# A change to a kernel

A Trainium2 kernel in raw Bass. Each change is traced through the code before it is run; then its result is given, and at the end why.

## The inputs

The reference program's inputs, by name, type and shape:

~~~text
L0_attn_a_x: float32 [4, 1024, 512]
L0_attn_a_Wqkv: float32 [512, 1536]
L0_attn_a_bqkv: float32 [1536]
L0_attn_a_Wo: float32 [512, 512]
L0_attn_a_bo: float32 [512]
L0_attn_b_W_in: float32 [5152, 512]
L0_attn_b_conv_w: float32 [4608, 1, 4]
L0_attn_b_conv_b: float32 [4608]
L0_attn_b_z_bias: float32 [512]
L0_attn_b_D: float32 [32]
L0_attn_b_W_out: float32 [512, 512]
L0_ffn_Wr: float32 [512, 8]
L0_ffn_br: float32 [8]
L0_ffn_Wd: float32 [8, 512, 16]
L0_ffn_bd: float32 [8, 16]
L0_ffn_Wu: float32 [8, 16, 512]
L0_ffn_bu: float32 [8, 512]
~~~

## The kernel

This version passes the check below. Parts that the changes do not touch are left out, as marked.

~~~python
from contextlib import ExitStack
import concourse.bass as bass
from concourse import mybir
F32 = mybir.dt.float32
F32R = mybir.dt.float32r
BF16 = mybir.dt.bfloat16
ALU = mybir.AluOpType
ACT = mybir.ActivationFunctionType
AX = mybir.AxisListType
P = 128
NB = 4
L = 1024
D = 512
TT = L // P
HALF = TT // 2
KT = D // P
HB = 512
HEADS, HS = 16, 32
GROUPS = HEADS * HS // P
# ... lines 20 to 42 left out
def span(u):
    c, s = ORDER[u]
    t0 = max(c * HB, s * P)
# ... lines 46 to 56 left out
E, R = 8, 16
# ... lines 58 to 65 left out
TAPS = 4
# ... lines 67 to 77 left out
        self.sem, self.per = sem, per
    def wait(self, eng, n, k):
        eng.wait_ge(self.sem, n * self.per + (k + 1))
class Chain:
    def __init__(self, eng, sem, per, n):
        self.eng, self.sem, self.per, self.n, self.k = eng, sem, per, n, 0
# ... lines 84 to 86 left out
    def wait(self):
        self.eng.wait_ge(self.sem, self.n * self.per + self.k)
# ... lines 89 to 91 left out
    def end(self):
# ... lines 93 to 98 left out
def hybrid_layer(nc, x, Wqkv, bqkv, Wo, bo, W_in, conv_w, conv_b, z_bias, Dskip, W_out,
                 Wr, br, Wd, bd, Wu, bu, out):
    with ExitStack() as ctx:
        def sb(name, shape, dt=F32, at=ctx):
            return at.enter_context(nc.sbuf_tensor(name, shape, dt))
        def sem(name):
            return ctx.enter_context(nc.semaphore(name))
        def signal(name, per):
            return Signal(sem(name), per)
        in_dram = nc.dram_tensor("in_t", (CONV_TILES + KT, P, KT * P), F32, kind="Internal").ap()
        wout_dram = nc.dram_tensor("wout_t", (P, KT * D), F32, kind="Internal").ap()
        grid_dram = nc.dram_tensor("grid_t", (CROWS, 2 * L), F32, kind="Internal").ap()
        cum_dram = nc.dram_tensor("cum_t", (PAIRS, 4, 2 * NC, P), F32, kind="Internal").ap()
        ed_dram = nc.dram_tensor("ed_t", (NH, NC, P), F32, kind="Internal").ap()
        X = sb("X", [P, TT, D])
        with ExitStack() as c2:
            more_rows = sb("more_rows", [P, 2, KT, D], at=c2)
        uh = sb("uh", [P, KT, L], F32R)
        ul = sb("ul", [P, KT, L], F32R)
# ... lines 118 to 129 stand in the diff
        mask_ts = sb("mask_ts", [P, P], BF16)
        mask_st = sb("mask_st", [P, P], BF16)
        tri = sb("tri", [P, P])
        after = sb("after", [P, P], F32R)
        onesr = sb("onesr", [P, P], F32R)
        ones = sb("ones", [P, P])
        before = sb("before", [P, E, E])
        halfs = sb("halfs", [P, TT])
        headof = sb("headof", [P, 2])
        bqk = sb("bqk", [P, 2 * GROUPS])
        bvb = sb("bvb", [P, D])
        bob = sb("bob", [P, D])
# ... lines 142 to 147 left out
        wu = sb("wu", [P, D])
        bu3 = sb("bu3", [3 * E, D], F32R)
# ... lines 150 to 153 left out
        xh = sb("xh", [P, 2, D])
        sl = [sb(f"sl{i}", [CROWS, P], F32R) for i in range(2)]
        ps = ctx.enter_context(nc.psum_tensor("ps", [P, 8, HB], F32))
# ... lines 157 to 166 left out
        s_pre_ca = sem("s_pre_ca")
        s_pre_cd = sem("s_pre_cd")
        s_pre_tr = sem("s_pre_tr")
        s_pre_small = sem("s_pre_small")
        s_pre_low = sem("s_pre_low")
# ... lines 172 to 178 stand in the diff
        s_wv = sem("s_wv")
# ... lines 180 to 185 stand in the diff
        ln_var = signal("ln_var", 2)
        ln_rstd = signal("ln_rstd", 2)
        ln_xh = signal("ln_xh", TT)
        ln_tp = signal("ln_tp", TT)
        ln_hi = signal("ln_hi", TT)
# ... lines 191 to 196 left out
        qkw_hi = signal("qkw_hi", 1)
        qkw_lo = signal("qkw_lo", 1)
        pj = signal("pj", 4)
        pj_hi = signal("pj_hi", 4)
# ... lines 201 to 206 left out
        m_act = signal("m_act", 1)
        st_pe = signal("st_pe", 12)
        ex = signal("ex", 12)
        pv = signal("pv", 12)
        o_copied = signal("o_copied", 2)
        o_rec = signal("o_rec", 2)
        o_scaled = [signal(f"o_scaled{c}", 1) for c in range(2)]
# ... lines 214 to 216 left out
        g_exp = signal("g_exp", 2)
        g_w = signal("g_w", 2)
        t_pe = signal("t_pe", TT)
        t_act = signal("t_act", TT)
# ... lines 221 to 224 left out
        sp_act = signal("sp_act", 3)
        a_dve = signal("a_dve", 1)
        dc_pe = signal("dc_pe", 1)
        dc_act = signal("dc_act", 1)
        xzw_hi = signal("xzw_hi", 2 * KT)
        xzw_lo = signal("xzw_lo", 2 * KT)
        s_xz = [sem(f"s_xz{i}") for i in range(2)]
        xz_pe = signal("xz_pe", 8)
        xz_act = signal("xz_act", 8)
        xz_dve = signal("xz_dve", 4)
        xt_pe = signal("xt_pe", KT)
        xt_act = signal("xt_act", KT)
        bcw_hi = signal("bcw_hi", 1)
        bcw_lo = signal("bcw_lo", 1)
        s_bc = [sem(f"s_bc{i}") for i in range(2)]
        cp_pool = signal("cp_pool", 1)
        bc_pe = signal("bc_pe", 2)
        bc_act = signal("bc_act", 2)
        bc_dve = signal("bc_dve", 2)
        xd_pool = signal("xd_pool", 1)
# ... lines 245 to 254 left out
        xp_pool = signal("xp_pool", 1)
        sel_pool = signal("sel_pool", 4)
        st_pool = signal("st_pool", 1)
# ... lines 258 to 278 left out
        s_grain = sem("s_grain")
        s_gate = sem("s_gate")
        s_kone = sem("s_kone")
        s_bias = sem("s_bias")
        s_zero = sem("s_zero")
        gate = signal("gate", KT)
# ... lines 285 to 293 stand in the diff
        def start(eng, name):
            for s in SIGNALS_OF[name]:
                eng.sem_inc(s.sem, 1)
        with ExitStack() as c:
            tiles = sb("tiles", [P, 2, KT, KT * P], at=c)
            arow = sb("arow", [NH, D], at=c)
            sb("pre_room", [P, (205824 - 136192 - NH * 64) // 4], at=c)
            afterf = sb("afterf", [P, P], at=c)
            wdf = sb("wdf", [P, KT, ZC], at=c)
            buf = sb("buf", [3 * E, D], at=c)
            bul = sb("bul", [3 * E, D], F32R, at=c)
            stair = sb("stair", [STAIRS, P], at=c)
            sb("pre_room2", [P, 1392], at=c)
# ... lines 307 to 317 stand in the diff
            with ExitStack() as c2:
                wv = sb("wv", [P, 2, KT, D], F32R, at=c2)
            PR = sb("PR", [P, 4, 2, HB], at=c)
            EV[0][1] = sb("EV01", [P, L], F32R, at=c)
            EV[1] = [sb(f"EV1{i}", [P, L], F32R, at=c) for i in range(2)]
            QS = sb("QS", [STACK + 1, HOMES, L], F32R, at=c)
            KS = sb("KS", [STACK + 1, HOMES, L], F32R, at=c)
            mneg = sb("mneg", [P, 2, TT], at=c)
            mrow = sb("mrow", [2 * TT, P], F32R, at=c)
        with ExitStack() as c:
# ... lines 328 to 344 left out
        with ExitStack() as c:
            with ExitStack() as c2:
                xT = sb("xT", [P, KT, L], at=c2)
                zs = sb("zs", [P, KT, L], at=c2)
            gh = sb("gh", [P, KT, L], F32R, at=c)
            gl = sb("gl", [P, KT, L], F32R, at=c)
            Xtok = sb("Xtok", [P, NC, D], at=c)
            with ExitStack() as c2:
                a_raw = sb("a_raw", [P, NC, NH], at=c2)
                a_abs = sb("a_abs", [P, NC, NH], at=c2)
                a_f = sb("a_f", [P, NC, NH], at=c2)
                ah = sb("ah", [P, NC, NH], F32R, at=c2)
                al = sb("al", [P, NC, NH], F32R, at=c2)
                a_up = sb("a_up", [P, NC, NH], at=c2)
                a_1 = sb("a_1", [P, NC, 2, PAIRS], at=c2)
# ... lines 360 to 389 left out
        def stack(eng, pair, hh, which=(0, 1)):
            j = (2 * pair + hh) % 4
            for w in which:
                for r, part in enumerate(((0, 1, 0), (0, 0, 1))[w]):
                    eng.dma_start((QS, KS)[w][r * HS:(r + 1) * HS, home(pair, hh), :].bitcast(F32),
                                  EV[w][part][j * HS:(j + 1) * HS, :].bitcast(F32)).then_inc(s_stack[pair % 2][hh], 16)
        @block.sync
        def _(sp):
            def load(dst, src, s=s_load):
                sp.dma_start(dst, src, allow_slow_non_contiguous=True).then_inc(s, 16)
            sp.sem_inc(s_ysave, 64)
# ... lines 401 to 405 left out
            def group_weights(g):
                for w in range(2):
                    sp.dma_start(win_raw[:, 0, w, 1],
                                 Wqkv[:, bass.ds(g * P + w * D, P)].rearrange("(k p) n -> p k n", p=P)).then_inc(s_qkw, 16)
            def value_weights():
                sp.dma_start(wv_raw[:, 1], Wqkv[:, 2 * D:3 * D].rearrange("(k p) n -> p k n", p=P)).then_inc(s_wv, 16)
# ... lines 412 to 418 left out
            load(bqk[:, :], bqkv[0:2 * D].rearrange("(t p) -> p t", p=P))
# ... lines 420 to 422 left out
            load(bvb[:, :], bqkv[2 * D:3 * D].partition_broadcast(P))
# ... lines 424 to 446 left out
            sp.wait_ge(s_pre_act, KT)
            sp.dma_start(wout_dram, wo[:, :, :].rearrange("p k n -> p (k n)")).then_inc(s_pre_st, 16)
            for m in range(KT):
                for h in range(P // HD):
                    load(dsk[h * HD:(h + 1) * HD, m:m + 1],
# ... lines 452 to 458 stand in the diff
                    sp.dma_start(wo[:, :, :], Wo.rearrange("(k p) n -> p k n", p=P)).then_inc(s_wo, 16)
                    pj_lo.wait(sp, b * 4, first_at(1))
                    for hh in range(2):
                        stack(sp, 0, hh, (0,))
                    pj.wait(sp, b * 4, 4)
                    for hh in range(2):
                        sp.wait_ge(s_stack[0][hh], b * (4 * 96) + 96)
                    sp.sem_inc(s_tick, 1)
# ... lines 467 to 469 left out
                    for g in range(GROUPS - 1):
# ... lines 471 to 474 left out
                        if g < GROUPS - 2:
                            pj.wait(sp, b * 4 + g + 1, 4)
                            sp.sem_inc(s_tick, 1)
# ... lines 478 to 481 left out
                    def xz_weights(t):
                        r = (0 if t % 2 else Z_TILE) + t // 2
                        sp.dma_start(win_raw[:, t % 2, 0, 1].rearrange("p k n -> p (k n)"), in_dram[r]).then_inc(s_xz[t % 2], 16)
# ... lines 485 to 487 left out
                    def store_decays():
                        cm_low.wait(sp, b, 1)
                        for c4 in range(4):
                            for h in range(2):
                                rows_ = slice(c4 * NH + h * PAIRS, c4 * NH + (h + 1) * PAIRS)
# ... lines 493 to 495 left out
                        for c4 in range(4):
                            for h in range(2):
                                rows_ = slice(c4 * NH + h * PAIRS, c4 * NH + (h + 1) * PAIRS)
# ... lines 499 to 508 left out
                    def pair_decay(j, par):
                        two = bass.ds(j * 2, 2)
                        for c4 in range(4):
                            for h in range(2):
                                at = c4 * 32 + h * HD
                                src = ed_dram[bass.ds(j * 2 + h, 1), :, :].rearrange("h (e f) t -> h f e t", f=4)[:, c4]
                                sp.dma_start(edec[at:at + HD, par, :, :],
# ... lines 516 to 524 stand in the diff
                    for t in range(2, 2 * KT):
                        xz_pe.wait(sp, b, t - 1)
                        xz_weights(t)
                        if t == 2:
                            for par in range(2):
                                sp.dma_start(sg[par][:, :].bitcast(F32), grid_dram).then_inc(s_grid, 16)
# ... lines 531 to 542 left out
                    def save_y(j, q):
                        if q == 0:
                            gate.wait(sp, b, m_)
                            sp.sem_inc(s_tick, 1)
# ... lines 547 to 550 left out
                    for last in (False, True):
                        with (sp.Fori(0, KT - 1) if not last else ExitStack()) as i:
                            m_ = KT - 1 if last else i
                            for q in range(4):
                                j = m_ * 4 + q
                                if not last:
                                    bcw_lo.wait(sp, b * PAIRS + j + 2, 1)
                                    sp.sem_inc(s_tick, 1)
# ... lines 559 to 565 left out
                                if last and q == 3:
                                    xp_pool.wait(sp, b * PAIRS + j, 1)
# ... lines 568 to 571 left out
                    sp.wait_ge(s_ysave, b * (PAIRS * 64) + (PAIRS * 64 + 64))
                    w_pe.wait(sp, b * 2 + 1, TT)
                    sp.sem_inc(s_tick, 1)
                    group_weights(0)
                    load_tokens(b if end else b + 1)
                    sp.sem_inc(s_tick, 1)
# ... lines 578 to 586 stand in the diff
        def _(pe):
            start(pe, "tensor")
            pe.wait_ge(s_ident, 2)
            for n in range(ROW_TILES):
                pe.wait_ge(s_pre_in[n % ROW_BUFS], (n // ROW_BUFS + 1) * 16)
                if n >= 2:
# ... lines 593 to 615 left out
            def three(dst, hi_l, lo_l, hi_r, lo_r, first, last):
                pe.matmul(dst, hi_l, hi_r, start=first, stop=False)
                pe.matmul(dst, hi_l, lo_r, start=False, stop=False)
                return pe.matmul(dst, lo_l, hi_r, start=False, stop=last)
# ... lines 620 to 633 left out
            def experts(n, f):
# ... lines 635 to 642 left out
                for t in range(TT + 1):
                    if t < TT:
                        if t % HALF == 0:
                            g_w.wait(pe, f, t // HALF + 1)
                        if t >= 2:
                            t_act.wait(pe, f, t - 1)
                        pe.transpose(ps[:, t % 2, 0:P], hg[:, t, :], ident[:, :])
                        pe.transpose(ps[0:3 * E, t % 2, P:2 * P], w3[:, t, :].bitcast(F32), ident[:, :]).then_inc(t_pe.sem, 1)
                    if t >= 1:
                        q = t - 1
                        t_act.wait(pe, f, q + 1)
# ... lines 654 to 674 left out
            with pe.Fori(0, NB) as b:
                def value_part(t, k):
                    if k == 0:
                        if t == 0:
                            wv_lo.wait(pe, b, 1)
# ... lines 680 to 692 left out
                def project(g, ch, first=False):
                    w, c = ch // 2, ch % 2
                    if ch == 0:
                        qkw_lo.wait(pe, b * 4 + g, 1)
                    elif not first:
                        pj_lo.wait(pe, b * 4 + g, ch)
                    cols = slice(c * HB, (c + 1) * HB)
# ... lines 700 to 728 left out
                def group_scores_a(p, pair, j):
                    tiles = MAX_GROUPS[j]
                    if j in (0, 4):
                        pe.wait_ge(s_stack[pair % 2][j // 4], (b * 4 + pair // 2) * 96 + 96)
# ... lines 733 to 738 left out
                def scores_b(p, pair, units):
                    for u in units:
                        c, s, t0, n = span(u)
                        if u == 0:
                            pe.wait_ge(s_mrow[pair % 2], b * (MROWS * 16) + mrow_count(pair) * 16)
                            if pair == 1:
                                pe.wait_ge(s_kone, b * 2 + 2)
                        ex.wait(pe, p, max(u - 1, 0))
                        if s * P >= c * HB:
                            for hh in range(2):
                                pe.matmul(ps[:, score_bank(u) + hh, 0:P], identb[:, :], mask_st[:, :], start=True, stop=False, skip_group_check=True)
                    for u in units:
                        c, s, t0, n = span(u)
                        for hh in range(2):
                            i = pe.matmul(ps[:, score_bank(u) + hh, 0:n], KS[:, home(pair, hh), s * P:(s + 1) * P],
                                          QS[:, home(pair, hh), t0:t0 + n], start=s * P < c * HB, stop=True, skip_group_check=True)
                        i.then_inc(st_pe.sem, 1)
                def weigh(p, g, hf, u):
                    c, s, t0, n = span(u)
                    at = t0 - c * HB
                    ex.wait(pe, p, u + 1)
                    if s == 0:
                        o_copied.wait(pe, p, c)
# ... lines 762 to 770 left out
                def keep_awake(bank):
                    for _ in range(4):
                        pe.matmul(ps[:, bank, :], onesr[:, :], uh[:, 0, 0:HB], start=True, stop=True)
# ... lines 774 to 804 left out
                scores_b(b * 8, 0, (0,))
                scores_b(b * 8, 0, (1,))
                v_done.wait(pe, b, TT)
                pe.sem_inc(s_tick, 1)
                for g in range(GROUPS):
                    for hf in range(2):
                        p = b * 8 + g * 2 + hf
                        pair = g * 2 + hf
                        ahead = (g, hf) != (GROUPS - 1, 1)
# ... lines 814 to 820 stand in the diff
                                for j in FILLING[k][1:]:
                                    group_scores_a(p + 1, pair + 1, j)
                            if k == SESSIONS - 1 and ahead:
                                turn_maxima(p + 1)
                            for u in WEIGHED[k]:
# ... lines 826 to 836 stand in the diff
                    return slice((c % 4) * 32, (c % 4 + 1) * 32), slice((c // 4) * P, (c // 4 + 1) * P)
                def decay_logits(t, tok):
                    if t >= 2:
                        al_dve.wait(pe, b, t - 1)
                    for k in range(KT):
                        i = three(ps[:, 2 + t % 2, 0:WIN], uh[:, k, tok], ul[:, k, tok],
# ... lines 843 to 852 left out
                def sums():
                    cm_dve.wait(pe, b, 1)
                    for k, src in enumerate((a_1, a_2)):
                        for c in range(NC):
                            rows_, cols = quarter(c)
                            i = pe.matmul(ps[rows_, 7, cols.start + k * 2 * P:cols.stop + k * 2 * P], src[:, c, :, :].rearrange("p h j -> p (h j)"), tri[:, :],
                                          start=True, stop=True)
                    i.then_inc(cm_pe.sem, 1)
                def turn_x(t):
                    xz_dve.wait(pe, b, t + 1)
                    if t >= 1:
                        xt_act.wait(pe, b, t)
                    else:
                        dc_act.wait(pe, b, 1)
# ... lines 867 to 871 left out
                for t in range(2 * KT):
                    xzw_lo.wait(pe, b, t + 1)
                    if t == 3:
                        al_dve.wait(pe, b, TT)
                    if t % 2 == 0 and t >= 2:
                        xz_act.wait(pe, b, t - 1)
# ... lines 878 to 900 left out
                def mix(n, par, ahead, occ):
# ... lines 902 to 939 left out
                    xd_pool.wait(pe, n, 1)
                    for c in range(NC):
                        rows_, cols = quarter(c)
# ... lines 943 to 956 left out
                    st_pool.wait(pe, n, 1)
                    for c in range(NC):
                        rows_, cols = quarter(c)
# ... lines 960 to 962 left out
                    xp_pool.wait(pe, n, 1)
                    for c in range(NC):
                        rows_, cols = quarter(c)
# ... lines 966 to 974 left out
                xt_act.wait(pe, b, KT)
                pe.sem_inc(s_tick, 1)
# ... lines 977 to 988 left out
        def _(act):
            start(act, "scalar")
            for n in range(ROW_TILES):
# ... lines 992 to 994 left out
                for r in range(2):
                    act.wait_ge(s_pre_pe, n * KT + r + 1)
                    act.copy(tiles[:, par, r, :], ps[:, par * KT + r, :]).then_inc(s_pre_ca, 1)
# ... lines 998 to 1001 left out
            act.copy(bu3[:, :], buf[:, :]).then_inc(s_pre_small, 1)
            act.copy(wdr[:, :, 0:ZC], wdf[:, :, :]).then_inc(s_pre_small, 1)
            for k in range(KT):
                act.wait_ge(s_pre_tr, k + 1)
                act.copy(wo[:, k, :], ps[:, k, :]).then_inc(s_pre_act, 1)
            act.wait_ge(s_pre_tr, KT + 1)
            act.copy(waw[:, :, 0:NH], ps[:, 4, 0:KT * NH].rearrange("p (k n) -> p k n", k=KT)).then_inc(s_pre_small, 1)
            def turn(n, tiles=range(TT)):
                for t in tiles:
                    ln_tp.wait(act, n, t + 1)
                    act.copy(uh[:, :, t * P:(t + 1) * P],
                             ps[:, t % 2, :].rearrange("p (k n) -> p k n", k=KT)).then_inc(ln_hi.sem, 1)
            def experts(n, f, meanwhile=None):
                def exponentials(h):
                    hs = slice(h * HALF, (h + 1) * HALF)
                    g_in.wait(act, f, h + 1)
                    act.activation(gex[:, hs, :], ge_[:, hs, :], ACT.Exp).then_inc(g_exp.sem, 1)
# ... lines 1019 to 1023 left out
                for t in range(TT):
# ... lines 1025 to 1030 left out
                    act.copy(w3T[:, t % 2, :], ps[0:3 * E, t % 2, P:2 * P]).then_inc(t_act.sem, 1)
            def group_hi(n):
                act.wait_ge(s_qkw, n * 32 + 32)
                act.copy(win[:, 0, :, 0], win_raw[:, 0, :, 1]).then_inc(qkw_hi.sem, 1)
            def wout_split():
                bcw_lo.wait(act, b * PAIRS + PAIRS - 1, 1)
                act.wait_ge(s_wout, b * 16 + 16)
                act.copy(woh[:, :, :], wout_raw).then_inc(wout_hi.sem, 1)
            def pair_hi(n, par, occ):
                act.wait_ge(s_bc[par], occ * 32 + 32)
                act.copy(win[:, par, :, 0], raw[:, par]).then_inc(bcw_hi.sem, 1)
            def value_hi(n):
                act.wait_ge(s_wv, n * 16 + 16)
                for k in range(KT):
                    act.copy(wv[:, 0, k, :], wv_raw[:, 1, k, :]).then_inc(wv_hi.sem, 1)
            value_hi(0)
            group_hi(0)
            with act.Fori(0, NB) as b:
                def project_hi(g, ch, first):
# ... lines 1050 to 1054 left out
                    pj.wait(act, b * 4 + g, first_at(ch) if first else ch + 1)
                    act.sem_inc(s_tick, 1)
                    act.activation(EV[w][0][:, c * HB:(c + 1) * HB], ps[:, 4 + ch if first else 7, :], ACT.Identity,
                                   bias=bqk[:, g + w * GROUPS:g + w * GROUPS + 1]).then_inc(pj_hi.sem, 1)
                def maxima(p, pair):
                    m_pe.wait(act, p, 1)
                    if pair > 0:
                        act.wait_ge(s_mrow[1 - pair % 2], b * (MROWS * 16) + mrow_count(pair - 1) * 16)
                    act.copy(mrow[:, :], ps[0:2 * TT, 0, 0:P]).then_inc(m_act.sem, 1)
                    m_act.wait(act, p, 1)
                    first = home(pair, 0)
                    if mrow_parts(pair) == 1:
                        act.dma_start(QS[STACK:STACK + 1, first:first + 2, :].bitcast(F32), mrow[:, :].bitcast(F32)).then_inc(s_mrow[pair % 2], 16)
                    else:
                        for hh in range(2):
                            act.dma_start(QS[STACK:STACK + 1, home(pair, hh), :].bitcast(F32), mrow[hh * TT:(hh + 1) * TT, :].bitcast(F32)).then_inc(s_mrow[pair % 2], 16)
# ... lines 1071 to 1083 left out
                def exponentials(p, u):
                    n = span(u)[3]
                    st_pe.wait(act, p, u + 1)
                    act.activation(PR[:, u % 4, :, 0:n], ps[:, score_bank(u):score_bank(u) + 2, 0:n], ACT.Exp, scale=SCALE).then_inc(ex.sem, 1)
                def take(p, g, hf, c):
                    pv.wait(act, p, 4 if c == 0 else 12)
                    o_scaled[c].wait(act, b * 4 + g, 0)
                    if g + hf + c == 0:
                        act.wait_ge(s_bias, b + 1)
                    mine, other = slice(hf * 64, (hf + 1) * 64), slice((1 - hf) * 64, (2 - hf) * 64)
                    act.copy(den[mine, c, :], ps[other, 6, :])
# ... lines 1095 to 1105 stand in the diff
                                if u < UNITS:
                                    exponentials(p, u)
                            if hf == 0 and g < GROUPS - 1 and k < 4:
                                project_hi(g + 1, k, False)
                            if k == 1:
# ... lines 1111 to 1120 stand in the diff
                    act.wait_ge(s_xz[t % 2], (b * 4 + (t // 2 + 1)) * 16)
                    act.copy(win[:, t % 2, 0, 0], win_raw[:, t % 2, 0, 1]).then_inc(xzw_hi.sem, 1)
                for t in range(2):
                    xz_hi(t)
                turn(b * 4 + 2)
                al_dve.wait(act, b, TT)
                act.activation(a_abs[:, :, :], a_raw[:, :, :], ACT.Abs).then_inc(sp_act.sem, 1)
                sp_act.wait(act, b, 1)
                act.activation(a_abs[:, :, :], a_abs[:, :, :], ACT.Exp, scale=-1.0).then_inc(sp_act.sem, 1)
                sp_act.wait(act, b, 2)
                act.activation(a_abs[:, :, :], a_abs[:, :, :], ACT.Ln, bias=1.0).then_inc(sp_act.sem, 1)
                def wide(bank):
                    return ps[:, bank:bank + 2, :].rearrange("p a c -> p (a c)")
                def tokens_of_x(m):
                    xt_pe.wait(act, b, m + 1)
                    act.copy(Xtok[:, :, m * P:(m + 1) * P],
                             wide(6).rearrange("p (c n) -> p c n", c=NC)).then_inc(xt_act.sem, 1)
                for t in range(2 * KT):
# ... lines 1139 to 1143 left out
                    if t % 2:
                        act.activation(xT[:, m, :], wide(XZ_BANK[t]), ACT.Identity, scale=conv[:, m, TAPS - 1:TAPS],
                                       bias=conv[:, m, TAPS:TAPS + 1]).then_inc(xz_act.sem, 1)
                    else:
                        act.activation(zs[:, m, :], wide(XZ_BANK[t]), ACT.Silu, bias=zb[:, m:m + 1]).then_inc(xz_act.sem, 1)
                    if t == 1:
                        dc_pe.wait(act, b, 1)
                        act.activation(dec[:, :, :].rearrange("p c h -> p (c h)"), ps[:, 6, 0:NC * NH], ACT.Exp)
                        act.activation(etot[:, :, :].rearrange("p c h -> p (c h)"), ps[:, 6, WIN:WIN + NC * NH], ACT.Exp).then_inc(dc_act.sem, 1)
                        cm_pe.wait(act, b, 1)
                        act.copy(cums[:, 0, :], ps[:, 7, 0:2 * P])
                        act.copy(cums[:, 2, :], ps[:, 7, 2 * P:4 * P])
                        act.copy(cum2[:, :], ps[:, 7, 2 * P:4 * P]).then_inc(cm_act.sem, 1)
# ... lines 1157 to 1162 left out
                def tap(n, par, w):
                    if w == 0:
                        cp_pool.wait(act, n, 1)
                    bc_pe.wait(act, n, w + 1)
                    act.activation((Bt, Ct)[w][:, par, :], wide(2 * w), ACT.Identity, scale=cpt[:, par, w, TAPS - 1:TAPS],
                                   bias=cpt[:, par, w, TAPS:TAPS + 1]).then_inc(bc_act.sem, 1)
                def mix(n, par, ahead, later):
                    for a in range(2):
                        bt_pe.wait(act, n, a + 1)
                        act.copy(BT[:, a * 4:(a + 1) * 4, :], ps[:, 4 + 3 * a, :].rearrange("p (c n) -> p c n", c=4)).then_inc(bt_act.sem, 1)
# ... lines 1173 to 1179 left out
                    act.copy(dS[:, :, :].rearrange("p a t -> p (a t)"), ps[:, 4, 0:2 * P]).then_inc(ds_act.sem, 1)
# ... lines 1181 to 1209 left out
        def _(dve):
# ... lines 1211 to 1218 left out
            def tile_stats(n, t, src):
                dve.bn_stats(stats[:, t, :], src[:, t, :]).then_inc(s_stats, 1)
                if t % HALF == HALF - 1:
                    h = t // HALF
                    dve.wait_ge(s_stats, n * TT + (t + 1))
                    dve.sem_inc(s_tick, 1)
# ... lines 1225 to 1231 left out
            def lo(n, t):
                ln_hi.wait(dve, n, t + 1)
                tok = slice(t * P, (t + 1) * P)
                dve.tensor_tensor(ul[:, :, tok], ps[:, t % 2, :].rearrange("p (k n) -> p k n", k=KT),
                                  uh[:, :, tok].bitcast(F32), ALU.subtract).then_inc(ln_lo.sem, 1)
            def center(n, t, src):
                if t % HALF == 0:
                    ln_rstd.wait(dve, n, t // HALF + 1)
                if t >= 2:
                    ln_tp.wait(dve, n, t - 1)
                dve.tensor_scalar(xh[:, t % 2, :], src[:, t, :], mv[:, t, 0:1], rstd[:, t:t + 1],
                                  ALU.subtract, ALU.mult).then_inc(ln_xh.sem, 1)
# ... lines 1244 to 1268 left out
            def experts(n, f, stats_of, last_added, src=X, loaded=None):
# ... lines 1270 to 1275 left out
                def gate_logits(h):
                    ts = half(h)
                    lg = zf[:, ts, ER:ZC]
                    z_dve.wait(dve, f, (h + 1) * HALF)
                    ch.link(dve.tensor_reduce(gmx[:, ts], lg, AX.X, ALU.max))
                    dve.tensor_tensor(ge_[:, ts, :], lg, bc(gmx[:, ts], 2, E), ALU.subtract).then_inc(g_in.sem, 1)
                def gate_shares(h):
                    ts = half(h)
                    g_exp.wait(dve, f, h + 1)
# ... lines 1285 to 1327 left out
            def pair_lo(n, par):
                bcw_hi.wait(dve, n, 1)
                dve.tensor_tensor(win[:, par, :, 1], raw[:, par], win[:, par, :, 0].bitcast(F32),
                                  ALU.subtract).then_inc(bcw_lo.sem, 1)
            def loaded(b, t):
                dve.wait_ge(s_x[t], b * 16 + 16)
                dve.sem_inc(s_tick, 1)
# ... lines 1335 to 1343 left out
            dve.tensor_tensor(bul[:, :], buf[:, :], bu3[:, :].bitcast(F32), ALU.subtract).then_inc(s_pre_bul, 1)
            dve.wait_ge(s_pre_small, 2)
            dve.tensor_tensor(wdr[:, :, ZC:2 * ZC], wdf[:, :, :], wdr[:, :, 0:ZC].bitcast(F32), ALU.subtract).then_inc(s_pre_low, 1)
            dve.wait_ge(s_pre_small, 3)
            dve.tensor_tensor(waw[:, :, NH:2 * NH], ps[:, 4, 0:KT * NH].rearrange("p (k n) -> p k n", k=KT),
                              waw[:, :, 0:NH].bitcast(F32), ALU.subtract).then_inc(s_pre_low, 1)
            with dve.Fori(0, NB) as b:
# ... lines 1351 to 1356 left out
                def project_lo(g, ch, first):
                    w, c = ch // 2, ch % 2
                    cols = slice(c * HB, (c + 1) * HB)
                    pj_hi.wait(dve, b * 4 + g, first_at(ch) if first else ch + 1)
                    dve.scalar_tensor_tensor(EV[w][1][:, cols], ps[:, 4 + ch if first else 7, :],
                                             bqk[:, g + w * GROUPS:g + w * GROUPS + 1],
                                             EV[w][0][:, cols].bitcast(F32), ALU.add, ALU.subtract).then_inc(pj_lo.sem, 1)
                def behind(t):
                    if t < 2:
                        value(t)
                    elif t == 4:
                        project_lo(0, 0, True)
                    elif t == 5:
                        project_lo(0, 2, True)
# ... lines 1371 to 1373 left out
                project_lo(0, 1, True)
                project_lo(0, 3, True)
# ... lines 1376 to 1385 left out
                def invert(g, c, q):
                    if q == 0:
                        o_copied.wait(dve, b * 8 + g * 2 + 1, c + 1)
# ... lines 1389 to 1397 left out
                for g in range(GROUPS):
                    for hf in range(2):
                        p = b * 8 + g * 2 + hf
                        ahead = (g, hf) != (GROUPS - 1, 1)
                        for k in range(SESSIONS):
                            quarters = [(g - back, c, q) for back, c, q in QUARTERS[hf][k] if g >= back]
                            for i, j in enumerate(FILLING[k]):
                                if ahead:
                                    group_maxima(p + 1, j)
# ... lines 1407 to 1414 stand in the diff
                invert(GROUPS - 1, 0, 3)
                for q in range(4):
                    invert(GROUPS - 1, 1, q)
                dve.wait_ge(s_bias, b + 1)
                add_tiles(b * 2, w_pe, w_add, 0, b * 4 + 1, X)
                experts(b * 4 + 1, b * 2, b * 4 + 2, lambda: w_add.wait(dve, b * 2, TT))
# ... lines 1421 to 1426 left out
                sp_act.wait(dve, b, 3)
                dve.tensor_scalar(a_raw[:, :, :], a_raw[:, :, :], 0.0, -1.0, ALU.max, ALU.mult).then_inc(s_ma, 1)
                dve.wait_ge(s_ma, b * 3 + 1)
                dve.tensor_tensor(a_f[:, :, :], a_raw[:, :, :], a_abs[:, :, :], ALU.subtract).then_inc(s_ma, 1)
# ... lines 1431 to 1433 left out
                dve.tensor_tensor(al[:, :, :], a_f[:, :, :], ah[:, :, :].bitcast(F32), ALU.subtract).then_inc(a_dve.sem, 1)
# ... lines 1435 to 1440 left out
                dve.tensor_tensor(a_2[:, :, :, :], by_pair(a_f), a_1[:, :, :, :], ALU.subtract).then_inc(cm_dve.sem, 1)
                def taps(dst, src, par_of, ticks, sig):
                    for k in range(1, TAPS):
                        i = dve.scalar_tensor_tensor(dst[:, k:L], src[:, 0:L - k], par_of(TAPS - 1 - k),
                                                     dst[:, k:L], ALU.mult, ALU.add)
# ... lines 1446 to 1448 left out
                def low_sums():
                    cm_act.wait(dve, b, 1)
                    dve.tensor_tensor(cums[:, 1, :], ps[:, 7, 0:2 * P], cums[:, 0, :].bitcast(F32), ALU.subtract)
                    dve.tensor_tensor(cums[:, 3, :], cum2[:, :], cums[:, 2, :].bitcast(F32), ALU.subtract).then_inc(cm_low.sem, 1)
                    dve.tensor_tensor(edx[:, :], ps[:, 7, 0:2 * P], cum2[:, :], ALU.add).then_inc(ed_in.sem, 1)
                ch = Chain(dve, s_xzc, 8, b)
                for m in range(KT):
                    xz_act.wait(dve, b, 2 * m + 2)
# ... lines 1457 to 1460 left out
                def conv_tap(n, par, w, k):
                    if k == 1:
                        bc_act.wait(dve, n, w + 1)
                    else:
                        dve.wait_ge(s_bcc[w], n * 2 + (k - 1))
                    dst, at = (Bt, Ct)[w], TAPS - 1 - k
                    dve.scalar_tensor_tensor(dst[:, par, k:L], wide(2 * w)[:, 0:L - k], cpt[:, par, w, at:at + 1],
                                             dst[:, par, k:L], ALU.mult, ALU.add).then_inc(
# ... lines 1469 to 1472 left out
                def mix(n, par, occ, ahead, later):
                    def masked(q):
                        g_pe.wait(dve, n, q // 2 + 1)
                        sel_pool.wait(dve, n, q + 1)
# ... lines 1477 to 1482 left out
                    xp_pool.wait(dve, n, 1)
# ... lines 1484 to 1507 left out
                def gate_tile(m, n):
# ... lines 1509 to 1518 left out
                    dve.sem_inc(s_tick, 1)
                    dve.tensor_copy(tile(gh), zm).then_inc(s_gate, 1)
                    dve.wait_ge(s_gate, at + 3)
                    dve.tensor_tensor(tile(gl), zm, tile(gh).bitcast(F32), ALU.subtract).then_inc(gate.sem, 1)
                for last in (False, True):
                    with (dve.Fori(0, KT - 1) if not last else ExitStack()) as i_:
                        m = KT - 1 if last else i_
                        for q in range(4):
                            n = b * PAIRS + m * 4 + q
                            mix(n, q % 2, b * 8 + m * 2 + q // 2, not (last and q == 3), not (last and q >= 2))
                            if last and q == 2:
                                wout_hi.wait(dve, b, 1)
                                dve.tensor_tensor(wol, wout_raw, woh[:, :, :].bitcast(F32), ALU.subtract).then_inc(wout_lo.sem, 1)
# ... lines 1532 to 1535 left out
        def _(pool):
# ... lines 1537 to 1580 left out
            def until(sig, n, k):
                sig.wait(pool, n, k)
                pool.sem_inc(s_tick, 1)
            def inverse_roots(n, halves=(0, 1)):
                for h in halves:
                    until(ln_var, n, h + 1)
                    hs = slice(h * HALF, (h + 1) * HALF)
                    pool.tensor_tensor(rstd[:, hs], veps[:, hs], halfs[:, hs], ALU.pow).then_inc(ln_rstd.sem, 1)
            def lo_in_place(hi, lo, raw):
                return pool.tensor_tensor(lo, raw, hi.bitcast(F32), ALU.subtract)
            def group_lo(n):
                until(qkw_hi, n, 1)
                lo_in_place(win[:, 0, :, 0], win[:, 0, :, 1], win_raw[:, 0, :, 1]).then_inc(qkw_lo.sem, 1)
            def value_lo(n):
                for k in range(KT):
                    until(wv_hi, n, k + 1)
                    i = lo_in_place(wv[:, 0, k, :], wv[:, 1, k, :], wv_raw[:, 1, k, :])
                i.then_inc(wv_lo.sem, 1)
# ... lines 1599 to 1601 left out
            with pool.Fori(0, NB) as b:
                inverse_roots(b * 4, (1,))
                until(ln_rstd, b * 4, 2)
                until(qkw_lo, b * 4, 1)
                pool.wait_ge(s_pre_st, 16 * 3)
                pool.sem_inc(s_tick, 1)
                for i, homes in enumerate((slice(0, 2), slice(2, HOMES))):
                    pool.memset(KS[STACK:STACK + 1, homes, :].bitcast(F32), 1.0).then_inc(s_kone, 1)
                    pool.wait_ge(s_kone, b * 2 + i + 1)
# ... lines 1611 to 1617 stand in the diff
                    pool.wait_ge(s_bias, b + 1)
                    pool.sem_inc(s_tick, 1)
# ... lines 1620 to 1626 stand in the diff
                    for c in range(2):
                        until(o_rec, b * 4 + g, c + 1)
# ... lines 1629 to 1634 stand in the diff
                for t in range(2 * KT):
                    until(xzw_hi, b, t + 1)
                    lo_in_place(win[:, t % 2, 0, 0], win[:, t % 2, 0, 1], win_raw[:, t % 2, 0, 1]).then_inc(xzw_lo.sem, 1)
                until(bcw_hi, b * PAIRS, 1)
                lo_in_place(win[:, 0, :, 0], win[:, 0, :, 1], raw[:, 0]).then_inc(bcw_lo.sem, 1)
                pool.memset(XP[:, :, :, :, :], 0.0)
                pool.memset(SB_[:, :, :, :], 0.0)
                until(dc_act, b, 1)
                pool.memset(etot[:, 0, :], 0.0).then_inc(s_zero, 1)
                pool.wait_ge(s_zero, b + 1)
                pool.sem_inc(s_tick, 1)
                def taps_of(n, j, par):
                    pool.tensor_copy(cpt[:, par, 0, :], conv[:, bass.ds(j + KT, 1), :].rearrange("p a k -> p (a k)"))
                    pool.tensor_copy(cpt[:, par, 1, :], conv[:, bass.ds(j + KT + PAIRS, 1), :].rearrange("p a k -> p (a k)")
                                     ).then_inc(cp_pool.sem, 1)
                def mix(n, j, par):
                    two = bass.ds(j * 2, 2)
                    until(ds_pe, n, 0)
                    pool.tensor_tensor(xd[:, :, :, :], Xtok[:, :, bass.ds(j * 2 * HD, 2 * HD)].rearrange("p c (h q) -> p c h q", h=2),
                                       bc(dec[:, :, two], 3, HD), ALU.mult).then_inc(xd_pool.sem, 1)
                    def keep(q):
                        until(seg_act, n, q + 1)
                        v = LM[:, q, :].rearrange("p (c t) -> p c t", t=P)
                        pool.affine_select(out=v, in_=v, compare_op=ALU.is_ge, fill=0.0, base=0,
                                           pattern=[[0, 4], [1, P]], channel_multiplier=-1).then_inc(sel_pool.sem, 1)
                    until(ya_pe, n, 0)
                    for h in range(2):
                        pool.tensor_copy(XP[:, :, h, h, :], Xtok[:, :, bass.ds(j * 2 * HD + h * HD, HD)])
                    pool.tensor_copy(E0[:, :, :, :], bc(etot[:, :, two].rearrange("p c h -> p h c"), 2, HD)).then_inc(xp_pool.sem, 1)
                    keep(0)
                    keep(1)
                    until(scan, n, 1)
# ... lines 1667 to 1669 left out
                    i.then_inc(st_pool.sem, 1)
# ... lines 1671 to 1673 left out
                until(xt_act, b, KT)
# ... lines 1675 to 1708 left out
~~~

## The check

Each version is built for the chip and then run in the instruction-level simulator with its race detector on. The run must end, and the outputs must be finite and agree with the reference within bounds. A version can fail by a data race, a semaphore race, a deadlock, NaN or inf, wrong values, a read of memory that it has not written, or a refusal by the build. The simulator fills memory that was never written with NaN and refuses most reads of bytes that still belong to an earlier tile.

## Change 1, to the kernel above

~~~diff
--- before.py
+++ after.py
@@ -118,12 +118,15 @@
         with ExitStack() as c2:
             wo = sb("wo", [P, KT, D], at=c2)
         with ExitStack() as c2:
+            wo_low = sb("wo_low", [P, KT, D], F32R, at=c2)
+        with ExitStack() as c2:
             raw = sb("raw", [P, 2, 2, KT, P], at=c2)
         woh = sb("woh", [P, KT, D], F32R)
         with ExitStack() as c2:
             win_raw = sb("win_raw", [P, 2, 2, 2, KT, P], at=c2)
         win = sb("win", [P, 2, 2, 2, KT, P], F32R)
         wout_raw = win_raw[:, 0].rearrange("p w s k n -> p (w s k n)").rearrange("p (k d) -> p k d", k=KT)
+        wo_high = win[:, 1].rearrange("p w s k n -> p (w s k n)").rearrange("p (k d) -> p k d", k=KT)
         wol = win[:, 0].rearrange("p w s k n -> p (w s k n)").rearrange("p (k d) -> p k d", k=KT)
         ident = sb("ident", [P, P])
         identb = sb("identb", [P, P], BF16)
@@ -172,7 +175,7 @@
         s_late = sem("s_late")
         s_tick = sem("s_tick")
         s_x = [sem(f"s_x{t}") for t in range(TT)]
-        s_out = [sem(f"s_out{t}") for t in range(TT)]
+        s_out = [sem(f"s_out{h}") for h in range(2)]
         s_stats = sem("s_stats")
         s_aggr = sem("s_aggr")
         s_gates = sem("s_gates")
@@ -180,6 +183,10 @@
         wv_hi = signal("wv_hi", KT)
         wv_lo = signal("wv_lo", 1)
         s_wo = sem("s_wo")
+        wo_hi = signal("wo_hi", 1)
+        wo_lo = signal("wo_lo", 1)
+        ot_hi = signal("ot_hi", 2)
+        ot_lo = [signal(f"ot_lo{c}", 1) for c in range(2)]
         s_wout = sem("s_wout")
         wout_hi = signal("wout_hi", 1)
         wout_lo = signal("wout_lo", 1)
@@ -285,9 +292,9 @@
         SIGNALS_OF = {
             "vector": [wout_lo, bcw_lo, ln_var, ln_xh, ln_lo, v_done, w_add, pj_lo, a_max, o_rec, z_dve, g_in, g_w, u_add,
                        al_dve, a_dve, cm_dve, cm_low, ed_in, xz_dve, bc_dve, scan, m_dve, y_mid, y_dve, gate],
-            "scalar": [o_copied, wout_hi, wv_hi, qkw_hi, xzw_hi, bcw_hi, ln_hi, pj_hi, m_act, ex, g_exp, t_act, sp_act, dc_act, xz_act, xt_act, bc_act,
+            "scalar": [wo_hi, ot_hi, o_copied, wout_hi, wv_hi, qkw_hi, xzw_hi, bcw_hi, ln_hi, pj_hi, m_act, ex, g_exp, t_act, sp_act, dc_act, xz_act, xt_act, bc_act,
                        bt_act, cm_act, ed_act, ds_act, dt_act, seg_act],
-            "gpsimd": [wv_lo, qkw_lo, xzw_lo, ln_rstd, *o_scaled, cp_pool, xd_pool, xp_pool, sel_pool, st_pool],
+            "gpsimd": [wo_lo, *ot_lo, wv_lo, qkw_lo, xzw_lo, ln_rstd, *o_scaled, cp_pool, xd_pool, xp_pool, sel_pool, st_pool],
             "tensor": [ln_tp, v_pe, w_pe, pj, a_pe, m_pe, st_pe, pv, z_pe, t_pe, u_pe, al_pe, dc_pe,
                        xz_pe, xt_pe, bc_pe, bt_pe, cm_pe, ds_pe, dt_pe, seg_pe, g_pe, yb_pe, ya_pe],
         }
@@ -307,11 +314,15 @@
             grid = sb("grid", [CROWS, 2 * L], at=c)
             rows = [X[:, i * KT:(i + 1) * KT, :] for i in range(2)] + [more_rows[:, i] for i in range(2)]
         with ExitStack() as c:
+            with ExitStack() as c2:
+                oth = sb("oth", [P, TT, D], F32R, at=c2)
             V = sb("V", [P, TT, D], at=c)
             EV = [[None, None], [None, None]]
             EV[0][0] = sb("EV00", [P, L], F32R, at=c)
             with ExitStack() as c2:
                 XN = sb("XN", [P, TT, D], at=c2)
+            with ExitStack() as c2:
+                OTL = sb("OTL", [P, GROUPS, L], F32R, at=c2)
             OT = sb("OT", [P, GROUPS, L], at=c)
             with ExitStack() as c2:
                 wv_raw = sb("wv_raw", [P, 2, KT, D], at=c2)
@@ -452,7 +463,7 @@
                          Dskip[m * 8 + h:m * 8 + h + 1].partition_broadcast(HD), s_late)
             sp.wait_ge(s_pre_st, 16 * 3)
             for t in range(TT):
-                sp.sem_inc(s_out[t], 16)
+                sp.sem_inc(s_out[t // HALF], 16)
             for end in (False, True):
                 with (sp.Fori(0, NB - 1) if not end else ExitStack()) as b_:
                     b = NB - 1 if end else b_
@@ -516,9 +527,9 @@
                                              src.rearrange("h e t -> (h e) t").partition_broadcast(HD)).then_inc(s_ed[par], 16)
                     for par in range(2):
                         sp.wait_ge(s_pre_out[par], ROW_TILES // 2 * 16)
-                    for t in range(2):
-                        xz_weights(t)
+                    xz_weights(0)
                     w_pe.wait(sp, b * 2, TT)
+                    xz_weights(1)
                     for par in range(2):
                         for w in range(2):
                             pair_weights(par, par, w)
@@ -578,9 +589,9 @@
                     for t in range(TT):
                         u_add.wait(sp, b * 2 + 1, t + 1)
                         sp.dma_start(out[bass.ds(b, 1), t * P:(t + 1) * P, :].rearrange("a p d -> p (a d)"), X[:, t, :]
-                                     ).then_inc(s_out[t], 16)
-            for t in range(TT):
-                sp.wait_ge(s_out[t], NB * 16 + 16)
+                                     ).then_inc(s_out[t // HALF], 16)
+            for h in range(2):
+                sp.wait_ge(s_out[h], (NB * 16 + 16) * HALF)
             sp.wait_ge(s_wv, NB * 16 + 16)
             sp.wait_ge(s_qkw, NB * 128 + 32)
         @block.tensor
@@ -814,7 +825,11 @@
                         for k in range(SESSIONS):
                             if ahead:
                                 group_scores_a(p + 1, pair + 1, FILLING[k][0])
-                            scores_b(p, pair, (2 * k + 2, 2 * k + 3))
+                            if k == 0:
+                                scores_b(p, pair, (2,))
+                                scores_b(p, pair, (3,))
+                            else:
+                                scores_b(p, pair, (2 * k + 2, 2 * k + 3))
                             if hf == 0 and g < GROUPS - 1 and k < 4:
                                 project(g + 1, k)
                             if ahead:
@@ -826,11 +841,11 @@
                                 weigh(p, g, hf, u)
                         if ahead:
                             scores_b(p + 1, pair + 1, (0, 1))
-                pe.wait_ge(s_wo, b * 16 + 16)
+                wo_lo.wait(pe, b, 1)
                 row_product(lambda dst, k, t0, first, end:
-                            pe.matmul(dst, OT[:, k, t0:t0 + P], wo[:, k, :], start=first, stop=end),
-                            b * 2, lambda: o_scaled[0].wait(pe, b * 4 + 2, 1), lambda: o_scaled[0].wait(pe, b * 4 + 3, 1),
-                            lambda: o_scaled[1].wait(pe, b * 4 + 3, 1))
+                            three(dst, oth[:, t0 // P, k * P:(k + 1) * P], OTL[:, k, t0:t0 + P], wo_high[:, k, :], wo_low[:, k, :], first, end),
+                            b * 2, lambda: ot_lo[0].wait(pe, b * 4 + 2, 1), lambda: ot_lo[0].wait(pe, b * 4 + 3, 1),
+                            lambda: ot_lo[1].wait(pe, b * 4 + 3, 1))
                 pe.wait_ge(s_pre_st, 16 * 3)
                 experts(b * 4 + 1, b * 2)
                 def quarter(c):
@@ -1095,11 +1110,20 @@
                     act.copy(OT[mine, g, c * HB:(c + 1) * HB], ps[mine, 6, :]).then_inc(o_copied.sem, 1)
                 exponentials(b * 8, 0)
                 exponentials(b * 8, 1)
+                def output_hi(g, c):
+                    o_scaled[c].wait(act, b * 4 + g, 1)
+                    act.copy(oth[:, c * HALF:(c + 1) * HALF, g * P:(g + 1) * P],
+                             OT[:, g, c * HB:(c + 1) * HB].rearrange("p (t n) -> p t n", n=P)).then_inc(ot_hi.sem, 1)
                 for g in range(GROUPS):
                     for hf in range(2):
                         p = b * 8 + g * 2 + hf
                         ahead = (g, hf) != (GROUPS - 1, 1)
                         for k in range(SESSIONS):
+                            if (hf, k) in ((0, 2), (1, 0)) and g > 0:
+                                output_hi(g - 1, hf)
+                            if (g, hf, k) == (1, 0, 3):
+                                act.wait_ge(s_wo, b * 16 + 16)
+                                act.copy(wo_high, wo[:, :, :]).then_inc(wo_hi.sem, 1)
                             for u in (2 * k + 2, 2 * k + 3):
                                 if u == UNITS - 1 and ahead:
                                     maxima(p + 1, g * 2 + hf + 1)
@@ -1111,10 +1135,12 @@
                                 take(p, g, hf, 0)
                                 if hf == 1 and g < GROUPS - 2:
                                     group_hi(b * 4 + g + 2)
-                        take(p, g, hf, 1)
                         if ahead:
                             for u in range(2):
                                 exponentials(p + 1, u)
+                        take(p, g, hf, 1)
+                for c in range(2):
+                    output_hi(GROUPS - 1, c)
                 experts(b * 4 + 1, b * 2)
                 act.wait_ge(s_late, 16 * LATE)
                 def xz_hi(t):
@@ -1407,8 +1433,8 @@
                                 if i == 0 and hf == 0:
                                     for quarter in quarters:
                                         invert(*quarter)
-                                    if g < GROUPS - 1 and k < 4:
-                                        project_lo(g + 1, k, False)
+                            if hf == 0 and g < GROUPS - 1 and k < 4:
+                                project_lo(g + 1, k, False)
                             if hf == 1:
                                 for quarter in quarters:
                                     invert(*quarter)
@@ -1611,7 +1637,7 @@
                     pool.sem_inc(s_tick, 1)
                 def residual():
                     for t in range(TT):
-                        pool.wait_ge(s_out[t], b * 16 + 16)
+                        pool.wait_ge(s_out[t // HALF], b * (16 * HALF) + 16 * HALF)
                         pool.sem_inc(s_tick, 1)
                         i = pool.tensor_tensor(X[:, t, :], XN[:, t, :], bob[:, :], ALU.add)
                     i.then_inc(s_bias, 1)
@@ -1620,7 +1646,20 @@
                 group_lo(b * 4 + 1)
                 until(qkw_lo, b * 4 + 1, 1)
                 residual()
+                def output_lo(g, c):
+                    until(ot_hi, b * 4 + g, c + 1)
+                    cols = slice(c * HB, (c + 1) * HB)
+                    pool.tensor_tensor(OTL[:, g, cols].rearrange("p (t n) -> p t n", n=P), OT[:, g, cols].rearrange("p (t n) -> p t n", n=P),
+                                       oth[:, c * HALF:(c + 1) * HALF, g * P:(g + 1) * P].bitcast(F32), ALU.subtract).then_inc(ot_lo[c].sem, 1)
+                def wo_part(k):
+                    i = pool.tensor_tensor(wo_low[:, k, :], wo[:, k, :], wo_high[:, k, :].bitcast(F32), ALU.subtract)
+                    if k == KT - 1:
+                        i.then_inc(wo_lo.sem, 1)
                 for g in range(GROUPS):
+                    if g == 2:
+                        until(wo_hi, b, 1)
+                        for k in range(KT):
+                            wo_part(k)
                     if g < GROUPS - 2:
                         group_lo(b * 4 + g + 2)
                         until(qkw_lo, b * 4 + g + 2, 1)
@@ -1629,6 +1668,7 @@
                         part = OT[:, g, c * HB:(c + 1) * HB]
                         pool.tensor_tensor(part, part, den[:, c, :], ALU.mult).then_inc(o_scaled[c].sem, 1)
                         until(o_scaled[c], b * 4 + g, 1)
+                        output_lo(g, c)
                 inverse_roots(b * 4 + 1)
                 inverse_roots(b * 4 + 2)
                 pool.wait_ge(s_late, 16 * LATE)
~~~

### Trace

1. The diff, hunk by hunk.
- `wo_low` (F32R) goes in a closed scope at the base shared by `wo`, `raw` and `woh`; `wo_high` is a view of `win[:, 1]`.
- `s_out` shrinks from 8 semaphores to 2. New signals are `wo_hi`, `wo_lo`, `ot_hi` (2 per group) and `ot_lo[0..1]`, listed under scalar and gpsimd.
- `oth` is placed at V's base and `OTL` at OT's base.
- SP: initial increments go to `s_out[t // HALF]`; `xz_weights(1)` moves behind `w_pe.wait`; the stores and final waits are regrouped.
- PE: `scores_b` is split for k = 0; the output product becomes `three(...)` on `oth`, `OTL`, `wo_high`, `wo_low`.
- ACT: `output_hi`, a copy into `wo_high`, and `take(p, g, hf, 1)` after the next pair's two exponentials.
- DVE: `project_lo` leaves the FILLING loop.
- Pool: residual waits, `output_lo`, and `wo_part` at g = 2.

2. Space and shapes. `oth` is 8·512·4 = 16 KiB over V of the same size. `OTL` is 4·1024·4 = 16 KiB over OT. `wo_low` is 8 KiB over `wo` and `woh`. Scopes close before the overlaid buffer is allocated, so nothing grows. `win[:, 1]` has 2·2·4·128 = 2048 elements = KT·D. Semaphores change by −6 + 5.

3. `s_out`. Initially each half gets 4·16 = 64. At b = 0 Pool waits for 64, at b = 1 for 128, at b = 3 for 256; the end waits for (64+16)·4 = 320 = 64 + 4·64. The Trainium skill's DMA page warns that DMAs sharing a semaphore can satisfy an intermediate count. Can that occur here? Every wait is for the full total, and the stores of b follow `u_add`, hence the residual of b, hence the wait itself. No later increment can fill the count.

4. Does ACT overwrite V while PE still weighs with it? `output_hi(0, 0)` writes `oth[:, 0:4, 0:128]` at (g, hf, k) = (1, 0, 2). ACT has by then passed `take` of (0, 1) with c = 1, which holds `pv.wait(act, p, 12)`, so all twelve units of that pair, and those of the pair before it, are read. The last group's copies follow the final `take(..., 1)`. Columns g·P of V belong to the four 32-wide heads of group g by the projection's layout; the `weigh` matmul lines are left out, but unit reads of group 1 on would be of other columns. DVE's next `value` follows `add_tiles` on `w_pe`, so PE is finished with `oth`.

5. Contents. `output_hi` runs for g = 0..2 at (g+1, 0, 2) and (g+1, 1, 0), and for g = 3 with both c after the loop. All 8·512 elements are filled. `oth[:, t, g*P + n]` equals `OT[:, g, t*P + n]`, which matches `oth[:, t0 // P, k*P:(k+1)*P]`. `OTL` is subtracted in place at identical addresses after `ot_hi`, the scaling having been waited for by `until(o_scaled[c], ...)`. `three` gives hi·hi + hi·lo + lo·hi with all four operands F32R.

6. Can Pool and ACT block each other? b = 0, g = 0: Pool does `group_lo(2)`, scales c = 0, then waits for `ot_hi` 1 from ACT at (1,0,2). ACT before that needs `o_scaled[0]` of group 0 (posted) and projections of group 2 (`qkw_lo` posted). Pool then scales c = 1, which ACT's `take(…, 1)` at the end of (1,0) requires, and `output_hi(0, 1)` at (1,1,0) after it. Pool goes on to `group_lo(3)`, whose `group_hi` is later in (1,1); PE needs it only at g = 2. g = 1 ends with ACT at (2,1,0). `wo_hi` was posted at (1,0,3), so `wo_part` starts at once. g = 3: ACT takes c = 1 first, DVE inverts both, Pool scales c = 0, ACT copies, and so on. The chain advances.

7. `wo`. ACT waits `s_wo` 16·b+16, copies, posts `wo_hi`; Pool subtracts in place over `wo`; PE waits `wo_lo`. PE's dropped `s_wo` wait is covered through ACT. The reload and the `raw` loads stand behind `w_pe`.

8. `wo_high` is also `win_raw[:, 1]`, since `win_raw` and `win` share a base. Who else writes there before the product ends? Group weights touch only index 0. `xz_weights(1)` writes `win_raw[:, 1, 0, 1]`, and now follows `w_pe.wait(sp, b * 2, TT)`. ACT's `xz_hi(1)` needs that load through `s_xz[1]`. Pool's low part follows `xzw_hi`. `xz_weights(0)` touches index 0 only. The moved line is what closes this.

9. The reordered `take`. `exponentials(p+1, 0)` writes `PR[:, 0]`, last read by unit 8 of p, and no longer has `pv` 12 in front. It waits for `st_pe` of p+1, posted by a matmul issued after all weighs of p. The tensor-engine page of the Trainium skill states that MATMULs complete in program order, so the read is over. Does PE need `o_copied` for those scores? `scores_b` with u = 0 waits `s_mrow`, `s_kone` and `ex` only; the first later `weigh` wants `o_copied`, and ACT reaches it.

10. Split `scores_b`: unit 2 waits for `ex` 1, unit 3 for `ex` 2, as before, with mask then product in each bank pair. `st_pe` still rises once per unit.

11. `project_lo` after all FILLING items: at k, DVE waits for the remaining group scores, issued by PE after `project(g+1, k)`, which needs only `pj_lo` of k−1. That was posted in session k−1. ACT's `pj_hi` also does not depend on it. Bank use of `group_scores_a` is partly left out.

12. Expert scratch at V's base (declarations left out): PE's expert products follow the row product on PE, so buffers fed by them come later; printed early targets `X`, `xh`, `uh` are outside that scope. Where `stats` lies is not shown.

13. Weighing. No printed line gives a fault. The riskiest access is ACT's write of `oth` over V, closed by `pv.wait(act, p, 12)` in the preceding `take`; next comes `wo_high`, closed by the moved `xz_weights(1)`. What remains is unseen layout of V and the scratch tiles. The forecast is a pass.

Verdict before the run: it passes the check (chance of passing: 79 in 100).

### Result

The version passed the check. It also gave the right result on a Trainium2 chip.

## Why change 1 passed

A near version failed with a data race:

~~~text
RaceCondition: Single-core race (core 0)
WRITE(oth) without proper synchronization with prior op READ(V) which is PE instruction #1525, but this WRITE is only synchronized with PE instructions through #1520.
Prior Instruction I-4084 :  PE Matmult wait:S[ex]>=R[PE_tmp_4071] out=[dt.float32@ps_set+265216:[[4096, 32], [1, 512]]] in=[dt.float32@PR_set+1024:[[4096, 128], [1, 512]], dt.float32@V_set+960:[[4096, 128], [1, 32]]] start_tensor_calc=False stop_tensor_calc=False tile_size=(128, 32) tile_position=(0, 64) 
[cut]
~~~

From that version to this one:

~~~diff
--- before.py
+++ after.py
@@ -1139,8 +1139,7 @@
                             for u in range(2):
                                 exponentials(p + 1, u)
-                        if not ahead:
-                            output_hi(g, 0)
                         take(p, g, hf, 1)
-                output_hi(GROUPS - 1, 1)
+                for c in range(2):
+                    output_hi(GROUPS - 1, c)
                 experts(b * 4 + 1, b * 2)
                 act.wait_ge(s_late, 16 * LATE)
~~~

The tightest place is `oth` laid over `V`. A token half of `oth` covers four of V's eight key tiles, but the c = 1 units still read key tiles 0 to 3. So c = 0 of the output being finished does not free the matching part of `V`.

In this version both copies of the last group stand after the final `take(p, g, hf, 1)`, whose `pv.wait(act, p, 4 if c == 0 else 12)` asks for all twelve units. Earlier groups are copied during the next group, behind the same wait.

The near version ran `output_hi(g, 0)` before that `take`, with the 4 of `take(p, g, hf, 0)` as the last `pv` wait before it. Its message names WRITE(oth) against READ(V) by PE #1525, with the order known only through #1520. The operand `V_set+960`, at 4096 elements per partition, is key tile 1, column 448. That is group 3, inside `oth[:, 0:4, 384:512]`. The output at `ps_set+265216` is partition 64, element 3072, so bank 6, the one `take` copies.

The deciding rule is the checker's, from the message: a write over bytes with a pending read must be ordered after that read. The overlay and the counts come from the code. The chip result is the separate run stated above.

The trace in hindsight. The forecast was right. Step 4 decided it: it found `oth` over V and closed it with `pv` 12, noting that the last group's copies follow the final `take(..., 1)`. Step 11 is false in "which needs only `pj_lo` of k−1": at k = 0 `project` waits for `qkw_lo` instead. The conclusion there stands. Step 4 rested on left-out `weigh` lines for the column layout. Step 9 rested on left-out values of WEIGHED, step 11 on unseen bank use, and step 12 on scratch declarations that are not printed. The pass settles those doubts for the simulator's checks. The message supports the column layout for group 3.

To carry over. When a buffer is overlaid on an attention operand and filled by output halves, check which later units still read the covered key tiles, and require the wait for the last of them rather than the one that finishes that output half.
